# A change to a kernel

A Trainium2 kernel in raw Bass. Each change is traced through the code before it is run; then its result is given, and at the end why.

## The inputs

From the reference program:

~~~python
kernel_name = 'mk_prb_d2_jaxref_r8_a19ec6'
~~~

The reference program's inputs, by name, type and shape:

~~~text
L0_attn_qz: float32 [8, 512, 128]
L0_attn_ternary_factor_u: float32 [1024, 128]
L0_attn_ternary_factor_v: float32 [1024, 128]
L0_ffn_Wr: float32 [8, 128]
L0_ffn_Wqkv: float32 [8, 128, 384]
L0_ffn_Wo: float32 [8, 128, 128]
L1_attn_Wq: float32 [128, 64]
L1_attn_Wk: float32 [128, 64]
L1_attn_Wv: float32 [128, 64]
L1_attn_Wo: float32 [64, 128]
L1_attn_UL0: float32 [4, 4]
L1_attn_UL1: float32 [8, 8]
L1_attn_UL2: float32 [16, 8]
L1_attn_UL3: float32 [32, 8]
L1_attn_VR0: float32 [4, 4]
L1_attn_VR1: float32 [8, 8]
L1_attn_VR2: float32 [16, 8]
L1_attn_VR3: float32 [32, 8]
L1_attn_UR0: float32 [4, 4]
L1_attn_UR1: float32 [8, 8]
L1_attn_UR2: float32 [16, 8]
L1_attn_UR3: float32 [32, 8]
L1_attn_VL0: float32 [4, 4]
L1_attn_VL1: float32 [8, 8]
L1_attn_VL2: float32 [16, 8]
L1_attn_VL3: float32 [32, 8]
L1_ffn_w_gate: int32 [384, 128]
L1_ffn_w_up: int32 [384, 128]
L1_ffn_w_down: int32 [128, 384]
~~~

## The kernel

This version passes the check below. Parts that the changes do not touch are left out, as marked.

~~~python
from contextlib import ExitStack
import concourse.bass as bass
import numpy as np
from concourse import mybir
F32 = mybir.dt.float32
F32R = mybir.dt.float32r
I32 = mybir.dt.int32
ALU = mybir.AluOpType
ACT = mybir.ActivationFunctionType
AX = mybir.AxisListType
P = 128
B, T, D = 8, 512, 128
TB = T // P
EPS = 1e-5
C, R = 16, 64
PAIRS = C // 2
FACTOR_SCALE = 0.03125
E, KSEL = 8, 64
# ... lines 19 to 30 left out
F_BANKS = 4
# ... lines 32 to 41 left out
N_ACT = sum(kind in BY_ACT for kind, _ in L1_STEPS)
N_DVE = NL - N_ACT
def emptied_before(step):
    own = step[0] in BY_ACT
    return sum((kind in BY_ACT) == own for kind, _ in L1_STEPS[:STEP_AT[step] + 1])
# ... lines 47 to 53 left out
assert sum(L1_IN_HALF) == NL
PREP_IN_HALF = [("pu", "pv", "pj"), ("tu", "tv")]
PREP_K = {"pu": 1, "pv": 2, "tu": 3, "tv": 4}
def middle_of(h):
    at = sum(L1_IN_HALF[:h])
    steps = L1_STEPS[at:at + L1_IN_HALF[h]]
# ... lines 60 to 73 left out
X_BANKS = 3
# ... lines 75 to 77 left out
while len(X_ORDER) % X_BANKS:
# ... lines 79 to 82 left out
def bank_user_before(work, among):
    n = X_AT[work]
    for back in range(X_BANKS, len(X_ORDER) + 1, X_BANKS):
# ... lines 86 to 88 left out
    assert False, work
def prep_index(g, k):
    return k - 1 if isinstance(g, int) and g < 0 else g * 4 + 3 + k
def build(nc, io):
    ctx = ExitStack()
    with ctx:
# ... lines 95 to 98 left out
        psum = ctx.enter_context(nc.psum_tensor("psum", [P, 8, 512], F32))
        bank = [psum[:, n] for n in range(8)]
        f_bank = bank[0:F_BANKS]
        o_bank = bank[4]
        x_banks = bank[5:8]
        last_banks, last_y_bank = [bank[6]] + bank[0:6], bank[7]
        def x_bank(work):
            return x_banks[X_AT[work] % X_BANKS]
        x_all = sb("x_all", [P, B, TB, D])
        xn1T = sb("xn1T", [P, B + 1, T])
# ... lines 109 to 119 left out
        u_hl, v_hl = (sb(n, [P, 2, 2, T], F32R) for n in ("u_parts", "v_parts"))
# ... lines 121 to 129 left out
        sums = sb("sums", [P, 2, 2])
# ... lines 131 to 137 left out
        ARENA, UPPER = 14400, 6924
        arena = sb("arena", [P, ARENA])
        KEPT = ARENA - T - 2 * B * (E // 2)
        tokens = arena[:, ARENA - T:ARENA]
        pick_at, pick_value = (view(arena[:, lo:lo + B * (E // 2)], (B, E // 2)) for lo in (KEPT, KEPT + B * (E // 2)))
# ... lines 143 to 146 left out
        uT_w, vT_w = sb_early("uT_w", [P, C * R]), sb_early("vT_w", [P, C * R])
        wg, wu = sb_early("wg", [P, HIDDEN]), sb_early("wu", [P, HIDDEN])
        upper = sb_early("upper", [P, UPPER])
        picked_hl = sb_early("picked_parts", [P, 2, 2, T], F32R)
        at, at_upper = [0], [0]
        def take(*shape):
            n = int(np.prod(shape))
            at[0] += n
            assert at[0] <= ARENA, at[0]
            return view(arena[:, at[0] - n:at[0]], shape)
        def take_upper(*shape):
            n = int(np.prod(shape))
            at_upper[0] += n
            assert at_upper[0] <= UPPER, at_upper[0]
            return view(upper[:, at_upper[0] - n:at_upper[0]], shape)
        xgT = take(E, B, KSEL)
        csg = take(E, B, KSEL)
        at[0] += 2 * E * B * KSEL // 2
        rvT = take(2, TB, E * B)
        rk_s = take(2, TB, E)
        iota1 = take(KSEL)
        picks = take(B, (E // 2) * NPICK)
        token_at = take(TB)
        causal = take(P)
        assert at[0] <= KEPT
        we, wo_e = take_upper(2, EW - P), view(arena[:, 3 * E * B * KSEL - 2 * P:3 * E * B * KSEL], (2, P))
        mark = at_upper[0]
# ... lines 174 to 180 stand in the diff
        wr_w = take_upper(E)
        wr_b = take_upper(B * (E * B + 1))
        xn_g = take_upper(2, TB, D)
        stats1 = take_upper(B, TB, 6)
        table = take_upper(TB, P)
        sels = [sel_r, v_hl[:].rearrange("p a b t -> p (a b) t")]
        xn_hl = u_hl
        table_hl = picked_hl[:, 0]
        values_hl = [picked_hl[:, 1, par, 0:TB * NPICK].rearrange("p (k c) -> p k c", k=TB) for par in range(2)]
        tk_val, tk_work, tk_mask, tk_pos, tk_rank = (xgT[0:E * B, e].rearrange("p b k -> p (b k)") for e in range(5))
        tk_m8 = small[0:E * B, 0:8]
        at[0] = 2 * E * B * KSEL
        e_raw = take(NA + NB_ + ND)
        wi = take(3 * HIDDEN).bitcast(I32)
        kqv_raw = take(2 * P)
        at[0] = 0
        u_raw, v_raw = take(T), take(T)
        u_tok, v_tok = take(2, TB, P), take(2, TB, P)
        th_first = [take(4, T), take(4, T)]
        gT = take(T)
        kmin, kexp, kf32, bs, bs6, ab, pre = (take(T) for _ in range(7))
        y_sb, gated, tg = kmin, ab, kexp
        pc = [take(2, T), take(2, T)]
# ... lines 204 to 206 left out
        assert at[0] <= KEPT
# ... lines 208 to 211 left out
        uv_hl = [sb(n, [P, 2, C * R], F32R) for n in ("uT_hl", "vT_hl")]
        gu_hl = [sb(n, [P, 2, HIDDEN], F32R) for n in ("gate_hl", "up_hl")]
        th_second = sb("th_second", [P, 4, T])
# ... lines 215 to 218 left out
        xn1_hl, xn2_hl = sel_r[:, 0:2], sel_r[:, 2:4]
# ... lines 220 to 223 left out
        s_x1 = sem("xn1_parts_ready")
# ... lines 225 to 233 left out
        s_sc, s_sm, s_pexp, s_pt, s_ptc = (sem(n) for n in ("scores_done", "shifted", "probs_ready", "probsT_done", "probsT_copied"))
        s_av, s_avc, s_yd, s_ys = (sem(n) for n in ("av_done", "av_copied", "expert_y_done", "expert_y_scaled"))
        s_ymv = [sem("expert_y_moved0"), sem("expert_y_moved1")]
# ... lines 237 to 240 left out
        s_prep_full, s_prep_free = sem("prep_bank_full"), sem("prep_bank_free")
        s_pj_full, s_pj_free = sem("projected"), sem("projection_added")
        s_us, s_vs_rdy = sem("u_parts_ready"), sem("v_parts_ready")
        s_f, s_th, s_out, s_oe = sem("scores_full"), sem("tanh_done"), sem("unit_done"), sem("o_evacuated")
# ... lines 245 to 256 left out
        consts = [(uT_w, io["uT"]), (vT_w, io["vT"]),
# ... lines 258 to 286 left out
        def later(n):
            return not (isinstance(n, int) and n < 2)
        def after_first(n):
            return not (isinstance(n, int) and n < 1)
# ... lines 291 to 293 left out
        def _(sp):
# ... lines 295 to 312 left out
            def move_rows(n, ep, par):
                sp.wait_ge(s_ys, n + 1)
                for half in range(2):
                    sp.dma_start(y_dram.ap().rearrange("(a r) (e h) q d -> r h e q a d", r=2, h=2)[half, par, ep],
                                 y_s[64 * half:64 * half + 64, par]).then_inc(s_ymv[par], 16)
# ... lines 318 to 335 left out
            for par in range(2):
                sp.wait_ge(s_ymv[par], 16 * E)
# ... lines 338 to 349 left out
        def _(pool):
            pool.memset(powc[:], -0.5).then_inc(s_powc, 1)
            pool.memset(ones[:], 1.0).then_inc(s_ones, 1)
            pool.memset(xn1T[:, B, :], 0.0).then_inc(s_ones, 1)
# ... lines 354 to 362 left out
            pool.wait_ge(s_ex, 1)
            pool.wait_ge(s_stage, 48)
            pool.tensor_copy(kqv_hl[:, 0], kqv_raw[:])
            pool.tensor_copy(e_str[:], e_raw[:]).then_inc(s_hi, 1)
            pool.wait_ge(s_hi, 1)
            pool.tensor_tensor(kqv_hl[:, 1], kqv_raw[:], kqv_hl[:, 0], ALU.subtract)
            pool.tensor_scalar(wg[:], wi_v[:, 0], W_SCALE, None, ALU.mult)
            pool.tensor_scalar(wu[:], wi_v[:, 1], W_SCALE, None, ALU.mult)
            pool.tensor_scalar(wd[:], wi_v[:, 2].rearrange("p (h d) -> p h d", h=HC), W_SCALE, None, ALU.mult).then_inc(s_hi, 1)
            pool.wait_ge(s_hi, 2)
            pool.tensor_copy(e_swp[64:128, :], e_raw[64:128, :]).then_inc(s_hi, 1)
            pool.wait_ge(s_hi, 3)
            pool.tensor_tensor(e_swp[0:64, :], e_raw[0:64, :], e_str[0:64, :], ALU.subtract).then_inc(s_hi, 1)
            pool.wait_ge(s_hi, 4)
# ... lines 377 to 391 stand in the diff
            split_weights(((u_w, w_hl[0]), (v_w, w_hl[1])), 4)
            with pool.Fori(0, B) as n:
                pool.wait_ge(s_stats2, n + 1)
                pool.tensor_tensor(rstd_s[:], ve[:], powc[:].broadcast_to([P, TB]), ALU.pow).then_inc(s_rstd2, 1)
        @block.vector
        def _(dve):
            chain = [0, 0]
            def link(ins):
                ins.then_inc(s_chain, 1)
                chain[1] += 1
                dve.wait_ge(s_chain, chain[0] + chain[1])
            def carry():
                nc.vector.memset(idle[:], 0.0)
            def loop(lo, hi, links, body):
                first = chain[0] + chain[1]
                with dve.Fori(lo, hi) as n:
                    chain[0], chain[1] = (n - lo if lo else n) * links + first, 0
                    body(n)
                    assert chain[1] == links, chain
                chain[0], chain[1] = first + (hi - lo) * links, 0
            def variances(n, mv):
# ... lines 413 to 415 left out
                link(ins)
# ... lines 417 to 420 left out
            def normalised(dst, n, mean, inv):
                for k in range(TB):
                    ins = nc.vector.tensor_scalar(dst[:, k], x_all[:, n, k], mean[:, k], inv[:, k],
                                                  ALU.subtract, ALU.mult)
                return ins
            def first_norm(n, par):
                nc.vector.tensor_copy(mr_s[:, par, 0], mv1[:, n, :, 0])
                link(nc.vector.tensor_copy(mr_s[:, par, 1], rstd1[:, n]))
                return normalised(xn_g[:, par], n, mr_s[:, par, 0].unsqueeze(2), mr_s[:, par, 1].unsqueeze(2))
            def part_statistics(h):
# ... lines 431 to 435 left out
                link(ins)
# ... lines 437 to 439 left out
                link(ins)
# ... lines 441 to 461 left out
            link(nc.vector.tensor_copy(table_hl[:, 0], table[:].rearrange("p k c -> p (k c)")))
            for par in range(2):
                nc.vector.tensor_copy(values_hl[par][:, :, 0:2], token_at.unsqueeze(2).broadcast_to([P, TB, 2]))
            nc.vector.tensor_tensor(table_hl[:, 1], table[:].rearrange("p k c -> p (k c)"), table_hl[:, 0], ALU.subtract)
# ... lines 466 to 469 left out
            link(nc.vector.tensor_scalar_add(tk_val, tk_work, 1.0))
            link(nc.vector.reciprocal(tk_val, tk_val))
            for n in range(KSEL // 8):
                left = tk_work if n else tk_val
                link(nc.vector.max(tk_m8, left))
                link(nc.vector.match_replace(tk_work, tk_m8, left, -1.0))
            link(nc.vector.tensor_tensor(tk_mask, tk_work, tk_val, ALU.is_lt))
            link(nc.vector.tensor_tensor_scan(tk_pos, ones[0:E * B, :], tk_mask, 0.0, ALU.mult, ALU.add))
# ... lines 478 to 480 left out
            def gather(n, par):
# ... lines 482 to 487 left out
                else:
                    link(ranks)
                xn = xn_g[:, par].rearrange("p k d -> p (k d)")
                nc.vector.tensor_tensor(values_hl[par][:, :, 2 + E:], value_of[:, :, :, n], values_hl[par][:, :, 2:2 + E], ALU.subtract)
                for k in range(TB):
                    ins = nc.vector.tensor_tensor(sels[par][:, k].rearrange("p (e q) -> p e q", e=E),
                                                  rk_s[:, par, k].unsqueeze(2).broadcast_to([P, E, KSEL]),
                                                  iota1.unsqueeze(1).broadcast_to([P, E, KSEL]), ALU.is_equal)
                dve.wait_ge(s_xgh, n + 1)
                nc.vector.tensor_tensor(xn_hl[:, par, 1], xn, xn_hl[:, par, 0], ALU.subtract).then_inc(s_sel, 1)
            gather(0, 0)
            gather(1, 1)
            loop(1, B // 2, 2, lambda m: [gather(m * 2 + par, par) for par in range(2)])
            dve.wait_ge(s_gx, B)
            nc.vector.tensor_copy(pick_at[:], picks.rearrange("p b (e s) -> p b e s", s=NPICK)[:, :, :, 0])
            for h in range(2):
# ... lines 504 to 509 stand in the diff
                    dve.wait_ge(s_ymv[par], m * 32)
                nc.vector.tensor_tensor(y_s[:, par], bank[7][:].rearrange("p (a m) -> p a m", a=TB),
                                        rinv.unsqueeze(2).broadcast_to([P, TB, P]), ALU.mult).then_inc(s_ys, 1)
            def expert(n, par, m):
                cg = csg[0:64, n].rearrange("p b q -> p (b q)")
                sg = csg[64:128, n].rearrange("p b q -> p (b q)")
                dve.wait_ge(s_q3, n * 3 + 1)
                if after_first(n):
                    dve.wait_ge(s_sc, n)
                nc.vector.tensor_tensor(t2q[0:64], bank[2][0:64], sg, ALU.mult)
                nc.vector.tensor_tensor(t2k[0:64], bank[2][64:128], sg, ALU.mult)
                dve.wait_ge(s_q3, n * 3 + 2)
                nc.vector.tensor_tensor(qf[0:64], bank[0][0:64], cg, ALU.mult)
                dve.wait_ge(s_q3, n * 3 + 3)
                link(nc.vector.tensor_tensor(kf[0:64], bank[1][0:64], cg, ALU.mult))
                nc.vector.tensor_tensor(qf[0:64], qf[0:64], t2q[0:64], ALU.add)
                nc.vector.tensor_tensor(kf[0:64], kf[0:64], t2k[0:64], ALU.add).then_inc(s_rope, 1)
                if after_first(n):
                    dve.wait_ge(s_pexp, n)
                    link(nc.vector.reciprocal(rinv[:], rsum[:]))
                    dve.wait_ge(s_pt, n)
                dve.wait_ge(s_sc, n + 1)
                link(nc.vector.scalar_tensor_tensor(s1[:], bank[4][:].rearrange("p (a m) -> p a m", a=TB), float(P) ** -0.5,
                                                    causal.unsqueeze(1).broadcast_to([P, TB, P]), ALU.mult, ALU.add))
                link(nc.vector.tensor_reduce(nmax[:], s1[:], AX.X, ALU.max))
                nc.vector.tensor_scalar(nmax[:], nmax[:], -1.0, None, ALU.mult).then_inc(s_sm, 1)
                if after_first(n):
                    expert_rows(n - 1, 1 - par, m if par else m - 1)
            expert(0, 0, 0)
            expert(1, 1, 0)
# ... lines 540 to 560 stand in the diff
                nc.vector.scalar_tensor_tensor(gT[:], bk[:], 0.5 * FACTOR_SCALE ** 2, gT[:], ALU.mult, ALU.add).then_inc(s_pj_free, 1)
            def evac_o(g, j, o, some_before):
                total = sums[:, o, j % 2:j % 2 + 1]
                dve.wait_ge(s_out, g * 8 + 4 * (o + 1))
                if some_before:
                    dve.wait_ge(s_pj_full, g)
                elif o == 0:
                    dve.wait_ge(s_parts, 6)
                nc.vector.tensor_scalar(o_hl[:, o, 0], o_bank[:], total, None, ALU.add).then_inc(s_oh, 1)
                dve.wait_ge(s_oh, g * 2 + o + 1)
                nc.vector.scalar_tensor_tensor(o_hl[:, o, 1], o_bank[:], total, o_hl[:, o, 0], ALU.add, ALU.subtract)\
                  .then_inc(s_oe, 1)
            def add_y(r, L):
                bk = x_bank(("y", r))
                dve.wait_ge(s_y, L * ROUNDS + r + 1)
# ... lines 576 to 581 left out
            def l1_statistics(L):
                wait_emptied(dve, ("back", 0), L)
                link(variances(L, mv_s))
# ... lines 585 to 588 left out
            def l1(step, L, bk):
# ... lines 590 to 595 left out
                elif kind == "norm":
                    dve.wait_ge(s_xh, L + 1)
                    nc.vector.tensor_tensor(xn2_hl[:, 1], bk[:], xn2_hl[:, 0], ALU.subtract).then_inc(s_ld, 1)
                elif kind == "kq":
# ... lines 600 to 605 left out
                    link(nc.vector.tensor_copy(q_stk[64:128], kf32[64:128]))
                    nc.vector.tensor_tensor(k_stk[64:128], kf32[0:64], k_stk[0:64], ALU.subtract).then_inc(s_stk, 1)
                    nc.vector.tensor_tensor(q_stk[0:64], kf32[64:128], q_stk[64:128], ALU.subtract).then_inc(s_stk, 1)
                elif kind == "v":
                    dve.wait_ge(s_vh, L + 1)
                    nc.vector.tensor_tensor(vl_stk[64:128], bk[64:128], vl_stk[64:128], ALU.subtract).then_inc(s_ld, 1)
                elif kind == "A":
# ... lines 613 to 616 left out
                    link(nc.vector.tensor_tensor_scan(pre[:], ones[:], ab[:], 0.0, ALU.mult, ALU.add))
# ... lines 618 to 623 left out
                elif kind == "den":
# ... lines 625 to 627 left out
                    link(nc.vector.reciprocal(small[:, TB:2 * TB], small[:, 0:TB]))
# ... lines 629 to 631 left out
                        ins = nc.vector.scalar_tensor_tensor(x_all[:, L, k], bk[:, k * P:(k + 1) * P], small[:, TB + k:TB + k + 1],
                                                             x_all[:, L, k], ALU.mult, ALU.add)
                    ins.then_inc(s_ld, 1)
                elif kind == "gate":
                    if f:
                        wait_emptied(dve, ("up", f - 1), L)
                    dve.wait_ge(s_tanh, L * HC + f + 1)
                    nc.vector.scalar_tensor_tensor(gated[:], tg[:], 1.0, bk[:], ALU.add, ALU.mult).then_inc(s_ld, 1)
                elif kind == "up":
                    dve.wait_ge(s_lf, s + 1)
                    wait_emptied(dve, ("gate", f), L)
                    dve.wait_ge(s_y, L * ROUNDS + (ROUNDS if f == HC - 1 else ROUNDS - 1))
                    nc.vector.scalar_tensor_tensor(hid[f], gated[:], 0.5, bk[:], ALU.mult, ALU.mult).then_inc(s_ld, 1)
                elif kind == "down":
                    dve.wait_ge(s_lf, s + 1)
# ... lines 647 to 655 stand in the diff
                link(nc.vector.tensor_copy(y_hl[0][:], kf32[:]))
                for e2 in range(E // 2):
                    nc.vector.tensor_scalar(selT[e2], tokens[:], pick_at[:, i, e2:e2 + 1], None, ALU.is_equal)
                nc.vector.tensor_tensor(y_hl[1][:], kf32[:], y_hl[0][:], ALU.subtract).then_inc(s_yp, 1)
# ... lines 660 to 668 stand in the diff
                if not attn:
                    add_g(i, 0)
                    for step in L1_STEPS:
                        l1(step, i - 1, last_banks[STEP_AT[step] % len(last_banks)])
                        if step == ("back", 0):
                            l1_statistics(i - 1)
                            l1_rows(i - 1)
                    return
                for h in range(HALVES):
                    j, o = h // 2, h % 2
                    g = i * PAIRS + j
                    some_before = second or j
                    if h == 0:
                        scatter_operands(i)
                    for work in MIDDLE[h]:
                        if work[0] == "sc":
                            start_g(i)
                        elif work[0] == "pu":
                            prep_u(g, g + 1 if some_before else None, (j + 1) % 2)
                        elif work[0] == "pv":
                            prep_v(g, (j + 1) % 2)
# ... lines 690 to 694 left out
                    if h == HALVES - 3:
                        dve.wait_ge(s_prep_full, prep_index(g, 2) + 1)
                        split_rows(i + 1)
# ... lines 698 to 710 left out
        def _(act):
            def copy(dst, src):
                return nc.scalar.activation(dst, src, ACT.Copy)
            def transposed(n, par):
                act.wait_ge(s_xT, n + 1)
                copy(xn1T[:, n], bank[par][:]).then_inc(s_xnT, 1)
            pairs(fori_of(act), transposed)
            act.wait_ge(s_lg, 1)
            nc.scalar.activation(tk_work, bank[2][0:E * B], ACT.Exp, scale=-1.0).then_inc(s_ex, 1)
            act.wait_ge(s_tkT, 1)
            copy(rvT[:].rearrange("p a k c -> p (a k c)"), bank[2][:]).then_inc(s_rv, 1)
            def picked(n, par):
                act.wait_ge(s_gath, n + 1)
                copy(xgT[:, :, n, :], bank[par][:].rearrange("p (e q) -> p e q", e=E))
                copy(csg[:, :, n, :], bank[2 + par][:].rearrange("p (e q) -> p e q", e=E))
                copy(picks[:, n], bank[4 + par][:, 0:(E // 2) * NPICK]).then_inc(s_gx, 1)
            def high_part(n, par):
# ... lines 728 to 733 stand in the diff
                act.wait_ge(s_pt, n + 1)
# ... lines 735 to 740 stand in the diff
                copy(avT[:].rearrange("p a m -> p (a m)"), bank[6][:]).then_inc(s_avc, 1)
            def expert(n, par):
                act.wait_ge(s_q3, n * 3 + 2)
                if after_first(n):
                    act.wait_ge(s_sc, n)
                copy(qf[64:128], bank[0][64:128])
                act.wait_ge(s_q3, n * 3 + 3)
                copy(kf[64:128], bank[1][64:128]).then_inc(s_qk_hi, 1)
                if after_first(n):
                    attended(n - 1, not later(n))
                act.wait_ge(s_vd, n + 1)
# ... lines 752 to 757 stand in the diff
                ins.then_inc(s_pexp, 1)
            act.wait_ge(s_gx, B)
# ... lines 760 to 773 stand in the diff
                    act.wait_ge(s_out, (q - 1) * 8)
                copy(tok[:, par].rearrange("p k c -> p (k c)"), bk[:]).then_inc(s_prep_free, 1)
            def tanh_unit(i, un):
                at = 2 * un % F_BANKS
                act.wait_ge(s_f, i * 128 + 2 * un + 2)
                since = 2 * TB if un % TB < 2 else TB
                if not (isinstance(i, int) and i == 0 and un < since):
                    act.wait_ge(s_out, i * 64 + un - since + 1)
                nc.scalar.activation(th_of(un), psum[:, at:at + 2], ACT.Tanh, scale=0.5 * FACTOR_SCALE ** 2).then_inc(s_th, 2)
            def l1(step, L, bk):
                kind, f = step
                s = L * NL + STEP_AT[step]
                if kind == "norm":
                    act.wait_ge(s_lf, s + 1)
# ... lines 788 to 790 left out
                    nc.scalar.activation(kexp[:], kmin[:], ACT.Exp).then_inc(s_exp, 1)
                elif kind == "v":
                    act.wait_ge(s_lf, s + 1)
                    copy(vl_stk[:], bk[:]).then_inc(s_vh, 1)
                elif kind == "B":
                    act.wait_ge(s_lf, s + 1)
                    if f:
                        wait_emptied(act, ("A", f - 1), L)
                    if f == NF - 1:
                        copy(bs6[0:64], bk[0:64]).then_inc(s_la, 1)
                    else:
                        copy(bs[:], bk[:]).then_inc(s_la, 1)
                elif kind == "gate":
                    act.wait_ge(s_lf, s + 1)
# ... lines 805 to 814 stand in the diff
                        l1(step, i - 1, last_banks[STEP_AT[step] % len(last_banks)])
                        if step == ("up", 0):
                            act.wait_ge(s_y, i * ROUNDS)
                            copy(y_sb[:], last_y_bank[:]).then_inc(s_ysb, 1)
                    return
                for h in range(HALVES):
                    j = h // 2
                    g = i * PAIRS + j
                    q = g + 1 if second or j else None
                    tanh_unit(i, h * TB + 2)
                    tanh_unit(i, h * TB + 3)
                    for work in MIDDLE[h]:
                        if work[0] == "pu":
                            prep_raw(g, 1, u_raw, sums[:, 1], (j + 1) % 2, q, x_bank(work))
                        elif work[0] == "pv":
                            prep_raw(g, 2, v_raw, sums[:, 0], (j + 1) % 2, q, x_bank(work))
                        elif work[0] == "tu":
                            prep_tok(g, 3, u_tok, (j + 1) % 2, q, x_bank(work))
                        elif work[0] == "tv":
                            prep_tok(g, 4, v_tok, (j + 1) % 2, q, x_bank(work))
# ... lines 835 to 848 left out
        def _(pe):
# ... lines 850 to 852 left out
            def transposes(n, par):
# ... lines 854 to 856 left out
                for k in range(TB):
                    ins = nc.tensor.transpose(bank[par][:, k * P:(k + 1) * P], xn_g[:, par, k], ident[:])
                ins.then_inc(s_xT, 1)
            def logits(n):
                pe.wait_ge(s_xnT, n + 1)
                return mm(bank[2][0:E * B], wr_b[:, n * E * B:(n + 1) * E * B], xn1T[:, n], n == 0, n == B - 1)
# ... lines 863 to 869 left out
            for a, src in enumerate((tk_rank, tk_val)):
                for k in range(TB):
                    ins = nc.tensor.transpose(bank[2][:, (a * TB + k) * 64:(a * TB + k + 1) * 64], src[:, k * P:(k + 1) * P],
# ... lines 873 to 875 left out
            def gather(n, par):
# ... lines 877 to 879 left out
                for out, parts in ((bank[par], xn_hl[:, par]), (bank[2 + par], table_hl)):
# ... lines 881 to 883 left out
                for e2 in range(E // 2):
                    for k in range(TB):
                        ins = mm(bank[4 + par][:, e2 * NPICK:(e2 + 1) * NPICK], sels[par][:, k, e2 * P:(e2 + 1) * P],
# ... lines 887 to 891 left out
            def probabilities_back(n, par, m, first):
                pe.wait_ge(s_pexp, n + 1)
                if not first:
                    pe.wait_ge(s_ptc, n)
                for a in range(TB):
                    ins = nc.tensor.transpose(bank[5][:, a * P:(a + 1) * P], s1[:, a], ident[:])
                ins.then_inc(s_pt, 1)
            def attend(n, par, m, first):
                pe.wait_ge(s_ptc, n + 1)
                pe.wait_ge(s_vs, n + 1)
                if not first:
                    pe.wait_ge(s_avc, n)
                for a in range(TB):
                    ins = mm(bank[6][:, a * P:(a + 1) * P], v_s[:, a], ptT[:, a])
                ins.then_inc(s_av, 1)
            def expert_out(n, par, m, first):
                pe.wait_ge(s_avc, n + 1)
                pe.wait_ge(s_wo[par], m * 16 + 16)
                if not first:
                    pe.wait_ge(s_ys, n)
                for a in range(TB):
                    ins = mm(bank[7][:, a * P:(a + 1) * P], avT[:, a], wo_e[:, par])
                ins.then_inc(s_yd, 1)
            def expert(n, par, m):
# ... lines 916 to 922 left out
                mm(bank[2][:], w[:, 2 * P:3 * P], xg).then_inc(s_q3, 1)
                mm(bank[0][:], w[:, 0:P], xg).then_inc(s_q3, 1)
                mm(bank[1][:], w[:, P:2 * P], xg).then_inc(s_q3, 1)
                if after_first(n):
                    probabilities_back(*before)
                    pe.wait_ge(s_vs, n)
                pe.wait_ge(s_xgs, n + 1)
                for a in range(TB):
                    ins = mm(bank[3][:, a * P:(a + 1) * P], xg_s[:, a * P:(a + 1) * P], w[:, 3 * P:4 * P])
                ins.then_inc(s_vd, 1)
                if after_first(n):
                    attend(*before)
                pe.wait_ge(s_rope, n + 1)
                pe.wait_ge(s_qk_hi, n + 1)
                if after_first(n):
                    pe.wait_ge(s_sm, n)
                for a in range(TB):
                    ins = mm(bank[4][:, a * P:(a + 1) * P], qf[:, a * P:(a + 1) * P], kf[:, a * P:(a + 1) * P])
                ins.then_inc(s_sc, 1)
                if after_first(n):
                    expert_out(*before)
            expert(0, 0, 0)
            expert(1, 1, 0)
# ... lines 946 to 954 stand in the diff
                return mm(bk[:], w_parts[:, 1, cols], x_parts[:, 0], False, True)
            def wait_bank(work, i, second):
                def emptied(user, i):
                    kind, n = user
                    g = i * PAIRS + n
                    if kind == "pj":
                        pe.wait_ge(s_pj_free, g)
                    elif kind == "sc":
                        pe.wait_ge(s_scf, i + 1)
                    elif is_prep(user):
                        pe.wait_ge(s_prep_free, prep_index(g, PREP_K[kind]) + 1)
                    elif kind == "y":
                        pe.wait_ge(s_yadd, (i - 1) * ROUNDS + n + 1)
                    else:
                        wait_emptied(pe, user, i - 1)
                user, in_batch_before = bank_user_before(work, lambda w: second or is_prep(w) and w != ("pj", 0))
                if not second and in_batch_before:
                    return
                emptied(user, i - 1 if in_batch_before else i)
                if in_batch_before and not is_prep(user):
                    user, _ = bank_user_before(work, is_prep)
                    emptied(user, i - 1)
            def prep(g, k, j, batch, bk):
                pair = slice(j * P, (j + 1) * P)
                if k in (1, 2) and isinstance(g, int) and g < 0:
                    ins = mm(bk[:], (uT_w if k == 1 else vT_w)[:, pair], xn1T[:, 0])
                elif k in (1, 2):
# ... lines 982 to 988 stand in the diff
                    for t in range(TB):
                        ins = nc.tensor.transpose(bk[:, t * P:(t + 1) * P], (u_raw if k == 3 else v_raw)[:, t * P:(t + 1) * P],
                                                  ident[:])
                ins.then_inc(s_prep_full, 1)
            def project(g, j, bk):
                pe.wait_ge(s_oe, g * 2)
                was = (j - 1) % PAIRS
                passes = [(o, a, b) for o in range(2) for a, b in ((0, 0), (0, 1), (1, 0))]
                for n, (o, a, b) in enumerate(passes):
                    ins = mm(bk[:], w_hl[o][:, a, was * D:(was + 1) * D], o_hl[:, o, b], n == 0, n == len(passes) - 1)
                ins.then_inc(s_pj_full, 1)
            def scatter(i, bk):
                pe.wait_ge(s_yp, i + 1)
                for e2 in range(E // 2):
# ... lines 1003 to 1005 left out
            def scores(i, un):
                j, u = un // UNITS, un % UNITS
                par, o, blk = j % 2, u // TB, u % TB
                if u == 0:
                    pe.wait_ge(s_us, i * PAIRS + j + 1)
                    pe.wait_ge(s_vs_rdy, i * PAIRS + j + 1)
                if not (isinstance(i, int) and i == 0 and 2 * un < F_BANKS):
                    pe.wait_ge(s_th, i * 128 + 2 * un + 2 - F_BANKS)
                cols = slice(blk * P, (blk + 1) * P)
                kept, sent = (v_hl, u_hl) if o == 0 else (u_hl, v_hl)
                for a, b in ((0, 0), (0, 1), (1, 0)):
                    for h in range(2):
                        rows = slice(64 * h, 64 * h + 64)
                        ins = mm(f_bank[(2 * un + h) % F_BANKS][:], kept[rows, par, a, cols], sent[rows, par, b], a == b, a == 1)
                        if a == 1:
                            ins.then_inc(s_f, 1)
            def weighted(i, un, first_batch):
# ... lines 1023 to 1025 left out
                if u == 0:
                    pe.wait_ge(s_prep_free, 4 if first_batch and j == 0 else prep_index(g - 1, 4) + 1)
                if blk == 0 and not (first_batch and j == o == 0):
                    pe.wait_ge(s_oe, g * 2 + o)
                pe.wait_ge(s_th, i * 128 + 2 * un + 2)
                tok = (v_tok, u_tok)[o]
# ... lines 1032 to 1042 left out
            def y_round(r, L, bk, first, last):
                wait_emptied(pe, ("C", 1) if r == 0 else ("D", r + 1), L)
                mm(bk[0:64], top_w[:, r], pc[0][:, r % 2], first, last)
                mm(bk[64:128], bot_w[:, r], pc[1][:, r % 2], first, last).then_inc(s_y, 1)
            def l1(step, L, bk):
# ... lines 1048 to 1064 left out
                        ins = nc.tensor.transpose(bk[:, t * P:(t + 1) * P], xn_s[:, t], ident[:])
                elif kind in ("kq", "v"):
                    ins = product(bk, kqv_hl, slice(0, P) if kind == "kq" else slice(P, 2 * P), xn2_hl)
                elif kind in ("A", "B", "C", "D"):
                    ins = spread(bk, kind, f)
                elif kind == "den":
                    for t in range(TB):
                        ins = mm(bk[:, t:t + 1], pc[0][:, (ROUNDS - 1) % 2, t * P:(t + 1) * P], zsel[:])
                elif kind == "yo":
                    for t in range(TB):
                        ins = mm(bk[:, t * P:(t + 1) * P], y_sb[:, t * P:(t + 1) * P], wo2[:])
                elif kind in ("gate", "up"):
                    ins = product(bk, gu_hl[kind == "up"], slice(f * P, (f + 1) * P), xn2_hl)
                elif kind == "down":
                    for t in range(TB):
# ... lines 1080 to 1091 stand in the diff
                L = i - 1
                if not attn:
                    wait_bank(("pj", 0), i, second)
                    project(i * PAIRS, 0, x_bank(("pj", 0)))
                    pe.wait_ge(s_prep_free, i * PAIRS * 4 + 4)
                    pe.wait_ge(s_th, i * 128 + 4)
                    for n, step in enumerate(L1_STEPS):
                        kind, f = step
                        if kind == "C" and f >= 2 or step == ("gate", 0):
                            r = f - 2 if kind == "C" else ROUNDS - 1
                            y_round(r, L, last_y_bank, r == 0, r == ROUNDS - 1)
                        if kind == "yo":
                            pe.wait_ge(s_ysb, 1)
                        if n >= len(last_banks):
                            wait_emptied(pe, L1_STEPS[n - len(last_banks)], L)
                        l1(step, L, last_banks[n % len(last_banks)])
                    return
                for h in range(HALVES):
# ... lines 1110 to 1113 left out
                    for work in MIDDLE[h]:
# ... lines 1115 to 1118 left out
                        elif kind == "pj":
                            if isinstance(i, int) and i == 0 and j == 1:
# ... lines 1121 to 1124 left out
                        elif is_prep(work):
                            wait_bank(work, i, second)
                            prep(g, PREP_K[kind], (j + 1) % PAIRS, i if j < PAIRS - 1 else i + 1, x_bank(work))
                        elif second:
                            wait_bank(work, i, second)
                            if kind == "yo":
                                pe.wait_ge(s_yadd, L * ROUNDS + ROUNDS)
                            l1(work, L, x_bank(work))
                    for ahead in range(h * TB + 4, h * TB + 6):
                        if h == HALVES - 1:
                            scores(i + 1, ahead - PAIRS * UNITS)
                        else:
                            scores(i, ahead)
                    for un in range(h * TB, h * TB + TB):
                        weighted(i, un, not second)
                    for r in range(ROUNDS):
# ... lines 1141 to 1147 stand in the diff
            iteration(0, True, False)
            with pe.Fori(1, B) as i:
                iteration(i, True, True)
            iteration(B, False, True)
def tables():
    half = NROT // 2
    inv = (np.float32(1.0) / np.float32(10000.0) ** (np.arange(half, dtype=np.float32) * np.float32(2.0) / np.float32(NROT))).astype(np.float32)
    ang = np.arange(T, dtype=np.float32)[:, None] * inv
    cos, sin = np.cos(ang).astype(np.float32), np.sin(ang).astype(np.float32)
    at = np.arange(P)
    same = at[:, None] // KSEL == at[None, :] // KSEL
    seen = same & (at[:, None] >= at[None, :])
    return {
        "table": np.concatenate([cos, cos, -sin, sin], axis=1),
        "causal": np.where(seen, 0.0, MASKED).astype(np.float32),
        "ident": np.eye(P, dtype=np.float32),
        "tokens": np.tile(np.arange(T, dtype=np.float32), (P, 1)),
        "token_at": (np.arange(TB)[None, :] * P + at[:, None]).astype(np.float32),
        "iota1": np.tile(np.arange(1, KSEL + 1, dtype=np.float32), (P, 1)),
        "zsel": (at >= 64).astype(np.float32)[:, None],
    }
def laid_out(x):
# ... lines 1170 to 1175 left out
    ea, eb, ed = (np.zeros((DH, NF * P), f32) for _ in range(3))
    top, bot = (np.zeros((NF * P, DH), f32) for _ in range(2))
# ... lines 1178 to 1195 left out
    assert f + DH == NF * P
# ... lines 1197 to 1223 left out
~~~

## The check

Each version is built for the chip and then run in the instruction-level simulator with its race detector on. The run must end, and the outputs must be finite and agree with the reference within bounds. A version can fail by a data race, a semaphore race, a deadlock, NaN or inf, wrong values, a read of memory that it has not written, or a refusal by the build. The simulator fills memory that was never written with NaN and refuses most reads of bytes that still belong to an earlier tile.

## Change 1, to the kernel above

~~~diff
--- before.py
+++ after.py
@@ -174,7 +174,9 @@
         xg_s = take_upper(T)
         t2q, t2k = take_upper(T), take_upper(T)
         qf, kf = take_upper(T), take_upper(T)
-        v_s, s1, ptT, avT = (take_upper(TB, P) for _ in range(4))
+        v_s, s1, ptT = (take_upper(TB, P) for _ in range(3))
+        at_upper[0] += 2 * P
+        avT = take_upper(TB, P)
         y_s = take_upper(2, TB, P)
         nmax, rsum, rinv = take_upper(TB), take_upper(TB), take_upper(TB)
         at_upper[0] = mark
@@ -377,15 +379,18 @@
             for lo, n in ((2 * P, NA), (NA + 2 * P, NA + NB_), (NA + NB_, NA + NB_ + ND)):
                 ins = pool.tensor_tensor(e_str[64:128, lo:n], e_raw[64:128, lo:n], e_str[64:128, lo:n], ALU.subtract)
             ins.then_inc(s_prep_w, 1)
-            pool.wait_ge(s_ymv[0], 16 * E)
-            pool.wait_ge(s_ymv[1], 16 * E)
             def split_weights(pairs, done):
                 for w, parts in pairs:
                     pool.tensor_copy(parts[:, 0], w[:]).then_inc(s_hi, 1)
                 pool.wait_ge(s_hi, 4 + done + len(pairs))
                 for w, parts in pairs:
                     pool.tensor_tensor(parts[:, 1], w[:], parts[:, 0], ALU.subtract).then_inc(s_parts, 1)
-            split_weights(((uT_w, uv_hl[0]), (vT_w, uv_hl[1])), 0)
+            pool.wait_ge(s_sm, E)
+            split_weights(((uT_w, uv_hl[0]),), 0)
+            pool.wait_ge(s_av, E)
+            split_weights(((vT_w, uv_hl[1]),), 1)
+            pool.wait_ge(s_ymv[0], 16 * E)
+            pool.wait_ge(s_ymv[1], 16 * E)
             split_weights(((wg, gu_hl[0]), (wu, gu_hl[1])), 2)
             pool.wait_ge(s_parts, 4)
             pool.wait_ge(s_prep_full, 2)
@@ -504,6 +509,21 @@
                 rows = slice(64 * h, 64 * h + 64)
                 high, low = (picks[rows, :, base:base + (E // 2 - 1) * (NPICK + 2) + 1:NPICK + 2] for base in (2 + h, 2 + E + h))
                 nc.vector.tensor_tensor(pick_value[rows], high, low, ALU.add)
+            def split(raw, hl, par):
+                link(nc.vector.tensor_copy(hl[:, par, 0], raw[:]))
+                return nc.vector.tensor_tensor(hl[:, par, 1], raw[:], hl[:, par, 0], ALU.subtract)
+            def prep_u(g, q, par):
+                dve.wait_ge(s_prep_free, prep_index(g, 1) + 1)
+                if q is not None:
+                    dve.wait_ge(s_f, (q - 1) * 16)
+                split(u_raw, u_hl, par).then_inc(s_us, 1)
+            def prep_v(g, par):
+                dve.wait_ge(s_prep_free, prep_index(g, 2) + 1)
+                split(v_raw, v_hl, par).then_inc(s_vs_rdy, 1)
+            def split_rows(batch):
+                link(nc.vector.tensor_copy(xn1_hl[:, 0], xn1T[:, batch]))
+                nc.vector.tensor_tensor(xn1_hl[:, 1], xn1T[:, batch], xn1_hl[:, 0], ALU.subtract).then_inc(s_x1, 1)
+            split_rows(0)
             def expert_rows(n, par, m):
                 dve.wait_ge(s_yd, n + 1)
                 if after_first(m):
@@ -540,21 +560,12 @@
             expert(2, 0, 1)
             expert(3, 1, 1)
             loop(2, E // 2, 8, lambda m: [expert(m * 2 + par, par, m) for par in range(2)])
+            prep_u(-1, None, 0)
             dve.wait_ge(s_pexp, E)
             dve.wait_ge(s_ys, E - 1)
             link(nc.vector.reciprocal(rinv[:], rsum[:]))
+            prep_v(-1, 0)
             expert_rows(E - 1, 1, E // 2 - 1)
-            def split(raw, hl, par):
-                link(nc.vector.tensor_copy(hl[:, par, 0], raw[:]))
-                return nc.vector.tensor_tensor(hl[:, par, 1], raw[:], hl[:, par, 0], ALU.subtract)
-            def prep_u(g, q, par):
-                dve.wait_ge(s_prep_free, prep_index(g, 1) + 1)
-                if q is not None:
-                    dve.wait_ge(s_f, (q - 1) * 16)
-                split(u_raw, u_hl, par).then_inc(s_us, 1)
-            def prep_v(g, par):
-                dve.wait_ge(s_prep_free, prep_index(g, 2) + 1)
-                split(v_raw, v_hl, par).then_inc(s_vs_rdy, 1)
             def add_g(i, j):
                 bk = x_bank(("pj", j))
                 dve.wait_ge(s_pj_full, i * PAIRS + j)
@@ -647,9 +658,6 @@
                     wait_emptied(dve, ("yo", 0), L)
                     nc.vector.tensor_tensor(x_all[:, L], bk[:].rearrange("p (k d) -> p k d", k=TB), x_all[:, L],
                                             ALU.add).then_inc(s_ld, 1)
-            def split_rows(batch):
-                link(nc.vector.tensor_copy(xn1_hl[:, 0], xn1T[:, batch]))
-                nc.vector.tensor_tensor(xn1_hl[:, 1], xn1T[:, batch], xn1_hl[:, 0], ALU.subtract).then_inc(s_x1, 1)
             def scatter_operands(i):
                 dve.wait_ge(s_yl, i * 16 + 16)
                 link(nc.vector.tensor_tensor(y_weighted, y_rows[:], pick_value[:, i].unsqueeze(2).broadcast_to([P, E // 2, D]), ALU.mult))
@@ -660,9 +668,6 @@
             def start_g(i):
                 dve.wait_ge(s_scat, i + 1)
                 nc.vector.tensor_copy(gT[:], x_bank(("sc", 0))[:]).then_inc(s_scf, 1)
-            prep_u(-1, None, 0)
-            prep_v(-1, 0)
-            split_rows(0)
             dve.wait_ge(s_prep_w, 1)
             nc.vector.memset(bs6[64:128], 1.0)
             def iteration(i, attn, second):
@@ -728,6 +733,14 @@
                 act.wait_ge(s_xg, n + 1)
                 copy(xn_hl[:, par, 0], xn_g[:, par].rearrange("p k d -> p (k d)")).then_inc(s_xgh, 1)
             lagged(fori_of(act), high_part, picked)
+            def prep_raw(g, k, raw, total, par, q, bk):
+                act.wait_ge(s_prep_full, prep_index(g, k) + 1)
+                if not (isinstance(g, int) and g < 0):
+                    act.wait_ge(s_us if k == 1 else s_vs_rdy, g + 1)
+                    act.wait_ge(s_prep_full, prep_index(g, 1))
+                if q is not None:
+                    act.wait_ge(s_oe, (q - 1) * 2)
+                nc.scalar.activation(raw[:], bk[:], ACT.Copy, accum_out=total[:, par:par + 1]).then_inc(s_prep_free, 1)
             def picked_rows(n):
                 copy(xg_s[:], xgT[:, n].rearrange("p b q -> p (b q)")).then_inc(s_xgs, 1)
             def attended(n, first):
@@ -735,6 +748,8 @@
                 if not first:
                     act.wait_ge(s_av, n)
                 copy(ptT[:].rearrange("p a m -> p (a m)"), bank[5][:]).then_inc(s_ptc, 1)
+                if isinstance(n, int) and n == E - 1:
+                    prep_raw(-1, 2, v_raw, sums[:, 0], 0, None, bank[1])
                 act.wait_ge(s_av, n + 1)
                 if not first:
                     act.wait_ge(s_yd, n)
@@ -752,6 +767,8 @@
                 copy(v_s[:].rearrange("p a m -> p (a m)"), bank[3][:]).then_inc(s_vs, 1)
                 if not (isinstance(n, int) and n == E - 1):
                     picked_rows(n + 1)
+                else:
+                    prep_raw(-1, 1, u_raw, sums[:, 1], 0, None, bank[0])
                 act.wait_ge(s_sm, n + 1)
                 for a in range(TB):
                     ins = nc.scalar.activation(s1[:, a], s1[:, a], ACT.Exp, bias=nmax[:, a:a + 1], accum_out=rsum[:, a:a + 1])
@@ -760,14 +777,6 @@
             picked_rows(0)
             pairs(fori_of(act), expert, 2)
             attended(E - 1, False)
-            def prep_raw(g, k, raw, total, par, q, bk):
-                act.wait_ge(s_prep_full, prep_index(g, k) + 1)
-                if not (isinstance(g, int) and g < 0):
-                    act.wait_ge(s_us if k == 1 else s_vs_rdy, g + 1)
-                    act.wait_ge(s_prep_full, prep_index(g, 1))
-                if q is not None:
-                    act.wait_ge(s_oe, (q - 1) * 2)
-                nc.scalar.activation(raw[:], bk[:], ACT.Copy, accum_out=total[:, par:par + 1]).then_inc(s_prep_free, 1)
             def prep_tok(g, k, tok, par, q, bk):
                 act.wait_ge(s_prep_full, prep_index(g, k) + 1)
                 if q is not None:
@@ -805,10 +814,8 @@
                     if f:
                         wait_emptied(act, ("gate", f - 1), L)
                     nc.scalar.activation(tg[:], bk[:], ACT.Tanh, scale=0.5).then_inc(s_tanh, 1)
-            prep_raw(-1, 1, u_raw, sums[:, 1], 0, None, x_banks[0])
-            prep_raw(-1, 2, v_raw, sums[:, 0], 0, None, x_banks[1])
-            prep_tok(-1, 3, u_tok, 0, None, x_banks[2])
-            prep_tok(-1, 4, v_tok, 0, None, x_banks[0])
+            prep_tok(-1, 3, u_tok, 0, None, bank[2])
+            prep_tok(-1, 4, v_tok, 0, None, bank[3])
             def iteration(i, attn, second):
                 if not attn:
                     for step in L1_STEPS:
@@ -946,9 +953,6 @@
             with pe.Fori(1, E // 2) as m:
                 for par in range(2):
                     expert(m * 2 + par, par, m)
-            probabilities_back(E - 1, 1, E // 2 - 1, False)
-            attend(E - 1, 1, E // 2 - 1, False)
-            expert_out(E - 1, 1, E // 2 - 1, False)
             def product(bk, w_parts, cols, x_parts):
                 mm(bk[:], w_parts[:, 0, cols], x_parts[:, 0], True, False)
                 mm(bk[:], w_parts[:, 0, cols], x_parts[:, 1], False, False)
@@ -982,7 +986,9 @@
                     if j == 0 and k == 1:
                         pe.wait_ge(s_x1, batch + 1)
                     if isinstance(g, int) and g == 0 and k == 1:
+                        pe.wait_ge(s_x1, 1)
                         pe.wait_ge(s_parts, 2)
+                        pe.wait_ge(s_ys, E)
                     ins = product(bk, uv_hl[k - 1], pair, xn1_hl)
                 else:
                     pe.wait_ge(s_prep_free, prep_index(g, k - 2) + 1)
@@ -1080,12 +1086,14 @@
                         for h in range(HC):
                             ins = mm(bk[:, t * P:(t + 1) * P], hid[h][:, t * P:(t + 1) * P], wd[:, h], h == 0, h == HC - 1)
                 ins.then_inc(s_lf, 1)
-            for k in range(1, 5):
-                if k == 3:
-                    pe.wait_ge(s_ys, E)
-                if k == 4:
-                    pe.wait_ge(s_prep_free, 1)
-                prep(-1, k, 0, 0, x_banks[(k - 1) % X_BANKS])
+            last = (E - 1, 1, E // 2 - 1, False)
+            prep(-1, 1, 0, 0, bank[0])
+            prep(-1, 2, 0, 0, bank[1])
+            probabilities_back(*last)
+            prep(-1, 3, 0, 0, bank[2])
+            attend(*last)
+            prep(-1, 4, 0, 0, bank[3])
+            expert_out(*last)
             pe.wait_ge(s_prep_w, 1)
             pe.wait_ge(s_ones, 2)
             def iteration(i, attn, second):
@@ -1141,7 +1149,6 @@
                         if second and Y_AT[r] == h:
                             wait_bank(("y", r), i, second)
                             y_round(r, L, x_bank(("y", r)), True, True)
-            pe.wait_ge(s_x1, 1)
             pe.wait_ge(s_prep_free, 4)
             scores(0, 0)
             scores(0, 1)
~~~

### Trace

1. Hunks in order.
 - Upper region: a hole of 2*P words now precedes avT, so avT, y_s, nmax, rsum and rinv move up by 256 words.
 - Pool: the uT_w split moves behind `s_sm >= E`, the vT_w split behind `s_av >= E`, and the s_ymv waits now stand before the gate/up split.
 - DVE: split, prep_u, prep_v and split_rows are defined earlier. split_rows(0) runs before the experts, prep_u(-1) after the last expert, and prep_v(-1) before expert_rows(E-1).
 - ACT: prep_raw is defined earlier and called inside expert(7) on bank[0] and inside attended(7) on bank[1]. The prep_tok calls read bank[2] and bank[3].
 - PE: prep(-1, 1..4) use banks 0 to 3, interleaved with the tail of expert 7. prep(0, k=1) gains waits on s_x1 and s_ys. The s_x1 wait before scores(0,0) is gone.

2. Upper layout in words. The constant EW is left out; `w[:, 3 * P:4 * P]` shows at least 4P of weights, and wo is separate, so EW - P = 512 and we = 1024. Then xg_s 1024-1536, t2q and t2k to 2560, qf to 3072, kf to 3584, v_s to 4096, s1 to 4608, ptT to 5120, hole to 5376, avT to 5888, y_s to 6912, nmax 6912-6916, rsum 6916-6920, rinv 6920-6924. UPPER is 6924, so the assert holds exactly.

3. What lies over this later? The waits show that uv_hl and gu_hl reuse the early region. The allocator and the w_hl lines are left out. The printed early order is uT_w 1024, vT_w 1024, wg, wu, upper. w_hl is indexed as two parts of PAIRS*D = 1024, so two tensors take 4096 words. If uT_w starts the early group, they start the later one and HIDDEN is 384, upper starts at 2816 and uv_hl[0] at upper word 1280. Then uv_hl[0] is 1280-3328, uv_hl[1] is 3328-5376, the two gu_hl are 5376-6912 and th_second starts at 6912. The new hole puts avT exactly at the end of uv_hl[1], which supports this layout; it remains an inference.

4. Is uv_hl[0] free at s_sm = 8? It covers the tail of xg_s, t2q, t2k, qf and part of kf. DVE raises s_sm 8 after `dve.wait_ge(s_sc, n + 1)` with n = 7. PE's V product of expert 7 precedes that score matmul, and matmuls complete in program order. All readers are done.

5. Is uv_hl[1] free at s_av = 8? It covers the kf tail, v_s, s1 and ptT. Attend(7) is the last reader of v_s and ptT, and probabilities_back(7) is the last reader of s1. avT, which ACT writes next, starts at 5376, outside.

6. Pool counts: s_hi is 4 before. The splits wait for 5, then 6, then 8, then 10, each equal to what has been issued. s_parts climbs 1, 2, 4, 6, so `s_parts, 2` in PE's prep(0,1) still means both uv splits.

7. PSUM banks 0 to 3. Prep(-1,1) and (-1,2) write banks 0 and 1 after expert(7) has waited for s_rope 8 and s_qk_hi 8, which follow the reads of both. Bank 2 was read by t2q and t2k before s_rope 8. Bank 3 is rewritten after attend(7), which waited for s_vs 8. Scores(0,0) and (0,1) take banks 0 to 3 after `pe.wait_ge(s_prep_free, 4)`, so the four evacuations precede them.

8. Banks 5 to 7 for the first batch: wait_bank may return early there. Banks 5 and 6 were emptied under s_ptc 8 and s_avc 8, which PE waits for in attend and expert_out. Bank 7 is read by expert_rows(7), and `pe.wait_ge(s_ys, E)` in prep(0, 1) guards it; the scatter waits for s_yp, which DVE raises later than that read.

9. Deadlock? ACT in expert(7) waits for s_prep_full 1 before s_pexp 8. PE reaches prep(-1,1) after expert_out(6), which needs s_avc 7 (ACT attended(6), earlier in the same expert) and s_ys 6 (raised in DVE expert(6)). PE issues prep 1 and 2 before it waits for s_pexp 8. DVE's prep_u needs s_prep_free 1, which ACT gives before exp. prep_raw(-1,2) needs s_prep_full 2, already issued. Prep 3 needs s_prep_free 1 and prep 4 needs 2, raised after s_ptc 8. The chain advances.

10. Aliases in the arena: u_raw is words 0-512, which is xgT[:, 0], and v_raw is xgT[:, 1]; both were last read in experts 0 and 1. u_tok and v_tok cover experts 2 to 5. Expert 7's operand is at 3584-4096, which only a tanh buffer reuses, after the scores. split_rows(0) writes sel_r after `s_gx, B`, when all gathers have finished. u_hl and v_hl are also past their gather uses.

11. The waits that moved with prep_v: previously s_us and s_vs_rdy were raised after expert_rows(7), so scores(0, 0) and every tanh came after DVE's last read of rinv. Now prep_v(-1) raises s_vs_rdy before `expert_rows(E - 1, ...)`. Does anything else order that read before the first reuse of rinv's bytes?

12. rinv is words 6920-6924 and th_second begins at 6912 by step 3. Before the hole these twelve words lay at 6656-6668, under gu_hl, which s_ymv guards; the hole moved them into th_second. `since = 2 * TB if un % TB < 2 else TB` indicates that units 2 and 3 of each four use the single buffer th_second (th_of itself is left out). So tanh_unit(0, 2) or (0, 3) first writes slot 0.

13. Its waits: `act.wait_ge(s_f, ... 2 * un + 2)` is 6 for unit 2, and the s_out wait is skipped because un < since. PE's scores(0, 2) wait only for s_th 2; before them come s_prep_w, s_ones, s_prep_free 4, s_us 1 and s_vs_rdy 1. None follows expert_rows(7). The new s_ys wait sits in prep(0,1), inside MIDDLE. ACT runs units 2 and 3 ahead of MIDDLE; the matching PE lines are left out, but the later scores there begin at unit 4, so units 2 and 3 most likely precede it.

14. Meanwhile DVE's expert_rows(7) waits for s_yd 8 and s_ymv[1] at 96, then reads `rinv.unsqueeze(2)` while multiplying bank 7. The s_ymv wait is a DMA completion that PE and ACT do not share. ACT's tanh write and this DVE read are therefore unordered.

15. Weighing: counts, banks and waits elsewhere close. The fault most likely met first is ACT writing th_second over rinv before DVE's last scaling is ordered, which the race detector should report. It rests on the inferred placement, which the 256-word hole fits exactly. Forecast: a data race. If the placement is otherwise, the riskiest access is uv_hl[1], closed by `pool.wait_ge(s_av, E)`.

Verdict before the run: it fails with a data race (chance of passing: 35 in 100).

### Result

The version failed with a data race.

~~~text
RaceCondition: Single-core race (core 0)
WRITE(th_second) without proper synchronization with prior op READ(upper) which is DVE instruction #333, but this WRITE is only synchronized with DVE instructions through #332.
Prior Instruction I-877 : DVE TensorTensor wait:S[expert_y_moved1]>=96 out=[dt.float32@upper_set+6400:[[6924, 128], [1, 512]]] in=[dt.float32@psum_set+3584:[[4096, 128], [1, 512]], dt.float32@upper_set+6920:[[6924, 128], [1, 4], [0, 128]]] op=AluOpType.mult  update:S[expert_y_scaled]++1
Current Instruction I-2276 : ACT Activation out=[dt.float32@th_second_set:[[2048, 128], [1, 1024]]] in=[dt.float32@psum_set:[[4096, 128], [1, 1024]], 0, 0.00048828125, 0] func=ActivationFunctionType.Tanh  update:S[tanh_done]+=2
~~~

## Trying a fix

Steps 12 to 14 found this: I-877, the DVE multiply reading upper word 6920, is rinv in expert_rows(7), and I-2276 is the tanh write to th_second. ACT lacks an order after that read; a wait on s_ys for E before its first tanh supplies it, whatever the layout.

~~~diff
--- before.py
+++ after.py
@@ -817,4 +817,5 @@
             prep_tok(-1, 3, u_tok, 0, None, bank[2])
             prep_tok(-1, 4, v_tok, 0, None, bank[3])
+            act.wait_ge(s_ys, E)
             def iteration(i, attn, second):
                 if not attn:
~~~

The eighth s_ys increment rides on the reported multiply, so every later tanh follows the reads of rinv and rsum. No count or space changes. DVE needs s_yd 8, which PE raises in expert_out(7) after prep 4 and s_avc 8; ACT gives all of that before the new wait, so no cycle appears. What remains is a second overlap or bank fault behind this one, which the printed waits do not show. Chance of passing: 84 in 100.

The patched version passed the check.

The run confirms that ACT's `act.wait_ge(s_ys, E)` orders the tanh write after the last scaling, not what a chip would do, as the patched version was not run there. It cures the fault and keeps every hunk. It orders more than the reported write needs: units 0 and 1, which likely write other buffers (`th_of` is left out), wait too. A PE wait on `s_ys` before `scores(0, 0)` would also order it, holding back the scores as well.

## Why change 1 failed

The rule: bytes that one engine still reads need an order before another engine rewrites them. It comes from the message, the code and the Trainium skill's architecture page, by which engines run in parallel unless a semaphore joins them; a chip may scale expert 7 by tanh values. Before the change PE's `s_ys` wait ahead of prep 3, and its `s_us`, `s_vs_rdy` and `s_x1` waits on the way to the scores, whose signals DVE then raised after `expert_rows(E - 1, ...)`, each put every tanh after this read. The change moved each wait or its signal, and by step 12's inferred layout the 256-word hole moved `rinv` from under `gu_hl` to under `th_second`.

The trace in hindsight. The forecast was right. Steps 11 to 14 decided it and hold.

Steps 2 and 3 rested on left-out constants and an assumed allocation order, step 12 on the left-out `th_of`, step 13 partly on left-out PE lines. The message settles that `th_second` overlaps the `rinv` read; its exact start at 6912 stays unprinted. The patched version passed with that overlap still in place.

To carry over. When a ready signal is moved ahead of an engine's last read, or the layout under that read is shifted, list every byte that the read uses, small scale vectors included, and find what orders it before another engine rewrites those bytes.
